# A change to a kernel

A Trainium2 kernel in Tile for eight cores. Each change is traced through the code before it is run; then its result is given, and at the end why.

## The reference

~~~python
import numpy as np
import jax
import jax.numpy as jnp
def _softmax(x, axis=-1):
    return jax.nn.softmax(x, axis=axis)
def _gelu(x):
    return jax.nn.gelu(x, approximate=True)
def _silu(x):
    return jax.nn.silu(x)
def _sigmoid(x):
    return jax.nn.sigmoid(x)
def _layernorm(x, axis=-1, eps=1e-5):
    m = jnp.mean(x, axis=axis, keepdims=True)
    v = jnp.var(x, axis=axis, keepdims=True)
    return (x - m) / jnp.sqrt(v + eps)
def _scatter_add(tgt, idx, src, axis=0):
    return tgt.at[idx].add(src)
def _segment_sum(src, seg, n):
    return jax.ops.segment_sum(src, seg, n)
kernel_name = 'mk_conv_seq_d1_conv_nchw256_175c51'
def setup_float32(seed: int = 0):
    np.random.seed(seed)
    _w = jnp.asarray
    def _rec_inputs():
        import jax
        import jax.numpy as jnp
        _gk = jax.random.key(0)
        x = 7.22e-05 + 1 * jax.random.normal(jax.random.fold_in(_gk, 1), (8, 256, 64, 64), jnp.float32)
        return x
    x = _rec_inputs()
    def _L0_conv_setup():
        import jax, jax.numpy as jnp
        import numpy as np
        from jax import lax
        C = 256
        BN_EPS = 1e-05
        key = jax.random.key(0)
        ks = jax.random.split(key, 8)
        N, H, W = (8, 64, 64)
        x = jax.random.normal(ks[0], (N, C, H, W), dtype=jnp.float32)
        wh = jax.random.normal(ks[1], (C, C), dtype=jnp.float32) * 0.02
        bh = jnp.zeros((C,), dtype=jnp.float32)
        ww = jax.random.normal(ks[2], (C, C), dtype=jnp.float32) * 0.02
        bw = jnp.zeros((C,), dtype=jnp.float32)
        conv_k = jax.random.normal(ks[3], (C, C, 3, 3), dtype=jnp.float32) * 0.02
        bn_w = jnp.ones((C,), dtype=jnp.float32)
        bn_b = jnp.zeros((C,), dtype=jnp.float32)
        bn_mean = jnp.zeros((C,), dtype=jnp.float32)
        bn_var = jnp.ones((C,), dtype=jnp.float32)
        gamma = jax.random.uniform(ks[4], (1,), dtype=jnp.float32)
        return {'x': x, 'wh': wh, 'bh': bh, 'ww': ww, 'bw': bw, 'conv_k': conv_k, 'bn_w': bn_w, 'bn_b': bn_b, 'bn_mean': bn_mean, 'bn_var': bn_var, 'gamma': gamma}
    _L0_conv_all = _L0_conv_setup()
    _L0_conv_in = {k: v for k, v in _L0_conv_all.items() if k in ('wh', 'bh', 'ww', 'bw', 'conv_k', 'bn_w', 'bn_b', 'bn_mean', 'bn_var', 'gamma', )}
    del _L0_conv_all
    return {
        "x": x,
        "L0_conv_wh": _L0_conv_in["wh"],
        "L0_conv_bh": _L0_conv_in["bh"],
        "L0_conv_ww": _L0_conv_in["ww"],
        "L0_conv_bw": _L0_conv_in["bw"],
        "L0_conv_conv_k": _L0_conv_in["conv_k"],
        "L0_conv_bn_w": _L0_conv_in["bn_w"],
        "L0_conv_bn_b": _L0_conv_in["bn_b"],
        "L0_conv_bn_mean": _L0_conv_in["bn_mean"],
        "L0_conv_bn_var": _L0_conv_in["bn_var"],
        "L0_conv_gamma": _L0_conv_in["gamma"],
    }
def reference_float32(x, L0_conv_wh, L0_conv_bh, L0_conv_ww, L0_conv_bw, L0_conv_conv_k, L0_conv_bn_w, L0_conv_bn_b, L0_conv_bn_mean, L0_conv_bn_var, L0_conv_gamma):
    import jax
    import jax.numpy as jnp
    def _L0_conv_ref(x, wh, bh, ww, bw, conv_k, bn_w, bn_b, bn_mean, bn_var, gamma):
        import jax, jax.numpy as jnp
        import numpy as np
        from jax import lax
        C = 256
        BN_EPS = 1e-05
        N, Cc, H, W = x.shape
        x_h = jnp.transpose(x, (0, 3, 1, 2)).reshape(N * W, Cc, H)
        x_w = jnp.transpose(x, (0, 2, 1, 3)).reshape(N * H, Cc, W)
        xh_ = jnp.transpose(jnp.mean(x, axis=3), (0, 2, 1)) @ wh.T + bh
        xw_ = jnp.transpose(jnp.mean(x, axis=2), (0, 2, 1)) @ ww.T + bw
        att_h = jax.nn.softmax(jnp.matmul(x_h, jnp.tile(xh_, (W, 1, 1))), axis=-1)
        att_w = jax.nn.softmax(jnp.matmul(x_w, jnp.tile(xw_, (H, 1, 1))), axis=-1)
        out_h = jnp.transpose(jnp.matmul(att_h, x_h).reshape(N, W, Cc, H), (0, 2, 3, 1))
        out_w = jnp.transpose(jnp.matmul(att_w, x_w).reshape(N, H, Cc, W), (0, 2, 1, 3))
        out = gamma[0] * (out_h + out_w) + x
        y = lax.conv_general_dilated(out, conv_k, (1, 1), ((1, 1), (1, 1)), dimension_numbers=('NCHW', 'OIHW', 'NCHW'))
        inv = bn_w / jnp.sqrt(bn_var + BN_EPS)
        y = y * inv[:, None, None] + (bn_b - bn_mean * inv)[:, None, None]
        return jax.nn.relu(y)
    def _gn(v, G=32, eps=1e-5):
        B_, C_, H_, W_ = v.shape
        g = v.reshape(B_, G, C_ // G, H_, W_)
        m = jnp.mean(g, axis=(2, 3, 4), keepdims=True)
        s = jnp.var(g, axis=(2, 3, 4), keepdims=True)
        return ((g - m) / jnp.sqrt(s + eps)).reshape(v.shape)
    def _ln_c(v, eps=1e-6):
        m = jnp.mean(v, axis=1, keepdims=True)
        s = jnp.var(v, axis=1, keepdims=True)
        return (v - m) / jnp.sqrt(s + eps)
    def _ln_t(v, eps=1e-5):
        m = jnp.mean(v, axis=-1, keepdims=True)
        s = jnp.var(v, axis=-1, keepdims=True)
        return (v - m) / jnp.sqrt(s + eps)
    def _to_tokens(v):
        B_, C_, H_, W_ = v.shape
        return v.reshape(B_, C_, H_ * W_).transpose(0, 2, 1)
    def _from_tokens(t, like):
        B_, C_, H_, W_ = like.shape
        return t.transpose(0, 2, 1).reshape(B_, C_, H_, W_)
    x = _L0_conv_ref(x, L0_conv_wh, L0_conv_bh, L0_conv_ww, L0_conv_bw, L0_conv_conv_k, L0_conv_bn_w, L0_conv_bn_b, L0_conv_bn_mean, L0_conv_bn_var, L0_conv_gamma)
    return x
_drawn_inputs = setup_float32
def setup_float32(seed=0):
    import zlib
    import numpy as np
    out = dict(_drawn_inputs(seed))
    spreads = {'L0_conv_bh': (0.0, 0.703),
     'L0_conv_bw': (0.0, 0.629),
     'L0_conv_bn_w': (1.0, 0.2),
     'L0_conv_bn_b': (0.0, 0.1),
     'L0_conv_bn_mean': (0.0, 0.1),
     'L0_conv_bn_var': (1.0, 0.2)}
    factors = {'L0_conv_wh': 8.0, 'L0_conv_ww': 8.0}
    for name, (base, spread) in spreads.items():
        noise = np.random.default_rng([zlib.crc32(name.encode()), seed]).standard_normal(out[name].shape)
        drawn = base * np.exp(spread * noise) if base else spread * noise
        out[name] = jnp.asarray(drawn.astype(out[name].dtype))
    for name, factor in factors.items():
        out[name] = (out[name] * factor).astype(out[name].dtype)
    return out
def setup_inputs():
    return {k: jnp.asarray(v).astype(jnp.bfloat16) for k, v in setup_float32(0).items()}
def reference(**inputs):
    out = reference_float32(**{k: v.astype(jnp.float32) for k, v in inputs.items()})
    return jax.tree.map(lambda v: v.astype(jnp.bfloat16), out)
~~~

## The kernel

This version passes the check below.

~~~python
import concourse.tile as tile
from concourse import mybir, bass
from concourse.libnrt import PhysicalAddress, logical_to_physical_core_id, get_dma_mask_from_physical
BF = mybir.dt.bfloat16
F32 = mybir.dt.float32
ACT = mybir.ActivationFunctionType
ALU = mybir.AluOpType
AX = mybir.AxisListType
CH = [(0, 4), (4, 4)] + [(8 * k, 8) for k in range(1, 7)] + [(56, 4), (60, 4)]
SHIFT = 64.0
P = 128
def input_shard_spec():
    return {"x": (("core_a", "core_b", "hbm"), None, None, None)}
def kernel(tc, ins, outs):
    nc = tc.nc
    x = ins["x"]
    out = outs[0]
    with tc.sbuf_pool(name="keep", bufs=1) as keep, tc.sbuf_pool(name="evac", bufs=2) as evac:
        stag = attention(tc, nc, ins, x, keep, evac)
        gather(tc, nc, out, stag)
def attention(tc, nc, ins, x, keep, evac):
    with (
        tc.sbuf_pool(name="att", bufs=1) as att,
        tc.sbuf_pool(name="work", bufs=3) as work,
    ):
        ident = keep.tile([P, P], BF, name="ident")
        acc = keep.tile([P, 2, 66, 66], BF, name="acc")
        V = keep.tile([P, 4, 2, 66, 32], BF, name="V")
        zh = V[:].rearrange("p t b h w -> p (t b h w)")[:, 0:8192].rearrange("p (b h w) -> p b h w", b=2, h=64)
        wT = keep.tile([P, 2, 3, 4, 256], BF, name="wT")
        bnp = keep.tile([P, 4, 2], F32, name="bnp")
        bnsc = keep.tile([P, 2, 2], F32, name="bnsc")
        stag = [keep.tile([P, 2, n * 64], BF, name=f"stag{k}") for k, (_, n) in enumerate(CH)]
        xr = att.tile([P, 2, 64, 64], BF, name="xr")
        xp = att.tile([P, 2, 65, 66], BF, name="xp")
        xwT = att.tile([P, 32, 256], BF, name="xwT")
        xhT = att.tile([P, 32, 256], BF, name="xhT")
        wraw = att.tile([P, 2, 2, 256], BF, name="wraw")
        wlT = att.tile([P, 2, 2, 256], BF, name="wlT")
        braw = att.tile([1, 2, 256], BF, name="braw")
        bctr = att.tile([1, 2, 256], BF, name="bctr")
        bsum = att.tile([1, 2], F32, name="bsum")
        wsum = att.tile([P, 2, 2], F32, name="wsum")
        ones1 = att.tile([1, P], BF, name="ones1")
        msk = att.tile([P, 2, 2], F32, name="msk")
        mean0 = att.tile([P, 64], BF, name="mean0")
        meand = att.tile([P, 2, 2, P], BF, name="meand")
        mine = [att.tile([P, 256], BF, name=f"mine{t}") for t in range(2)]
        every = [att.tile([P, 8, 256], BF, name=f"every{t}") for t in range(2)]
        xg = [att.tile([P, 8, 2, 256], BF, name=f"xg{t}") for t in range(2)]
        rall = att.tile([P, 64, 2, 2], F32, name="rall")
        gam_b = att.tile([P, 1], BF, name="gam_b")
        gam = att.tile([P, 1], F32, name="gam")
        ck = att.tile([P, 2, 2304], BF, name="ck")
        bnb = att.tile([P, 4, 2], BF, name="bnb")
        xv = x[0].rearrange("(b p) h w -> p b h w", p=P)
        nc.scalar.dma_start(out=wraw[:, 0], in_=ins["L0_conv_wh"].rearrange("(b p) c -> p b c", p=P))
        nc.scalar.dma_start(out=gam_b[:], in_=ins["L0_conv_gamma"][None, :].to_broadcast([P, 1]))
        for cb in range(2):
            for hh in range(2):
                nc.sync.dma_start(out=xr[:, cb, hh * 32:(hh + 1) * 32, :], in_=xv[:, cb, hh * 32:(hh + 1) * 32, :])
        nc.sync.dma_start(out=wraw[:, 1], in_=ins["L0_conv_ww"].rearrange("(b p) c -> p b c", p=P))
        nc.sync.dma_start(out=ck[:], in_=ins["L0_conv_conv_k"].rearrange("(b p) c i j -> p b (c i j)", p=P))
        nc.gpsimd.memset(ident[:], 0.0)
        nc.gpsimd.affine_select(out=ident[:], in_=ident[:], compare_op=ALU.not_equal, fill=1.0, base=0,
                                pattern=[[-1, P]], channel_multiplier=1)
        nc.gpsimd.dma_start(out=braw[:, 0], in_=ins["L0_conv_bh"][None, :])
        nc.gpsimd.dma_start(out=braw[:, 1], in_=ins["L0_conv_bw"][None, :])
        warm = att.tile([P, 1], F32, name="warm")
        nc.vector.memset(warm[:], 0.0)
        nc.scalar.activation(out=warm[:], in_=warm[:], func=ACT.Exp)
        nc.vector.memset(ones1[:], 1.0)
        nc.gpsimd.memset(xp[:, :, 64:65, :], 1.0)
        nc.gpsimd.memset(xp[:, :, :, 64:66], 1.0)
        nc.gpsimd.tensor_copy(out=gam[:], in_=gam_b[:])
        eo = lambda ap, e: ap.rearrange("c h (s e) -> c h s e", e=2)[:, :, :, e]
        def xpmul(cb):
            for e in range(2):
                nc.scalar.mul(out=xp[:, cb, 0:64, 32 - 32 * e:64 - 32 * e], in_=eo(xr[:, cb], e), mul=gam[:])
        def late_pool():
            for t, nm in enumerate(("L0_conv_bn_w", "L0_conv_bn_b", "L0_conv_bn_mean", "L0_conv_bn_var")):
                nc.gpsimd.dma_start(out=bnb[:, t], in_=ins[nm].rearrange("(b p) -> p b", p=P))
            nc.gpsimd.memset(acc[:, :, 0:1, :], 0.0)
            nc.gpsimd.memset(acc[:, :, 65:66, :], 0.0)
            nc.gpsimd.memset(acc[:, :, 1:65, 0:1], 0.0)
            nc.gpsimd.memset(acc[:, :, 1:65, 65:66], 0.0)
            for cb in range(2):
                for e in range(2):
                    nc.gpsimd.tensor_copy(out=acc[:, cb, 1:65, 33 - 32 * e:65 - 32 * e], in_=eo(xr[:, cb], e))
            bn()
        def bn():
            nc.gpsimd.tensor_copy(out=bnp[:], in_=bnb[:])
            std = att.tile([P, 2], F32, name="std")
            half = att.tile([P, 2], F32, name="half")
            tmpb = att.tile([P, 2], F32, name="tmpb")
            nc.gpsimd.memset(half[:], -0.5)
            nc.gpsimd.tensor_scalar(out=std[:], in0=bnp[:, 3], scalar1=1e-5, scalar2=None, op0=ALU.add)
            nc.gpsimd.tensor_tensor(out=std[:], in0=std[:], in1=half[:], op=ALU.pow)
            nc.gpsimd.tensor_tensor(out=bnsc[:, 0], in0=bnp[:, 0], in1=std[:], op=ALU.mult)
            nc.gpsimd.tensor_tensor(out=tmpb[:], in0=bnp[:, 2], in1=bnsc[:, 0], op=ALU.mult)
            nc.gpsimd.tensor_tensor(out=bnsc[:, 1], in0=bnp[:, 1], in1=tmpb[:], op=ALU.subtract)
        with tc.psum_pool(name="pS", bufs=3) as pS, tc.psum_pool(name="pO", bufs=2) as pO:
            def wtrans(t):
                pt = pS.tile([P, 2, 256], BF, name="pt", tag="S")
                for ob in range(2):
                    for cb in range(2):
                        nc.tensor.transpose(pt[:, cb, ob * P:(ob + 1) * P], wraw[:, t, ob, cb * P:(cb + 1) * P], ident[:])
                return pt
            def wprep(t, pt):
                nc.vector.reduce_sum(out=wsum[:, t], in_=pt[:], axis=AX.X)
                nc.vector.tensor_scalar(out=wsum[:, t], in0=wsum[:, t], scalar1=-1.0 / 256, scalar2=None, op0=ALU.mult)
                for cb in range(2):
                    nc.vector.tensor_scalar(out=wlT[:, t, cb], in0=pt[:, cb], scalar1=wsum[:, t, cb:cb + 1], scalar2=1.0 / 64,
                                            op0=ALU.add, op1=ALU.mult)
            src_w = lambda cb, p: xr[:, cb, 2 * p:2 * p + 2, :]
            src_h = lambda cb, p: xr[:, cb].rearrange("c h (q w) -> c (h q) w", q=2)[:, :, p]
            def xpose(dst, g, cb, src, eng):
                pt = pO.tile([P, 8, P], BF, name="ptx", tag="O")
                for k in range(8):
                    nc.tensor.transpose(pt[:, k], src(cb, g * 8 + k), ident[:])
                eng(out=dst[:, g * 8:(g + 1) * 8, cb * P:(cb + 1) * P], in_=pt[:])
            def lin(t):
                pl = pO.tile([P, 256], F32, name="pl", tag="O")
                nc.tensor.matmul(pl[:], lhsT=ones1[:], rhs=bctr[:, t], start=True, stop=False)
                for cb in range(2):
                    nc.tensor.matmul(pl[:], lhsT=meand[:, t, cb], rhs=wlT[:, t, cb], start=False, stop=cb == 1)
                nc.scalar.copy(out=mine[t][:], in_=pl[:])
            def mask(t, r0, r1):
                for q in range(2):
                    nc.vector.tensor_scalar(out=xg[t][:, r0:r1, q], in0=every[t][:, r0:r1], scalar1=msk[:, t, q:q + 1], scalar2=None, op0=ALU.mult)
            md0 = lambda cb: meand[:, 0, cb].rearrange("c (h q) -> c h q", q=2)
            md1 = lambda cb: meand[:, 1, cb].rearrange("c (q w) -> c q w", q=2)
            MS = {mybir.EngineType.PE, mybir.EngineType.DVE, mybir.EngineType.Activation, mybir.EngineType.Pool}
            with (
                nc.allow_low_precision(reason="means feed a bf16 matmul"),
                tc.collective(replica_groups=[list(range(8))], shared_outs=[e[:] for e in every], sems=2) as cc,
                tc.manual_schedule(engines=MS),
            ):
                ph = pS.tile([P, 2, 64], F32, name="ph", tag="S")
                pmh = ph[:]
                def hsum(cb, hh):
                    for r in range(hh * 32, hh * 32 + 32):
                        nc.tensor.matmul(pmh[:, cb], lhsT=ident[:], rhs=xr[:, cb, r, :], start=r == 0, stop=r == 63)
                def wsum8(hh):
                    pm = pS.tile([P, 256], F32, name="pm", tag="S")
                    for k in range(8):
                        nc.tensor.matmul(pm[:], lhsT=ident[:], rhs=xr[:, 1, hh * 32:(hh + 1) * 32, k * 8:(k + 1) * 8], start=k == 0, stop=k == 7)
                    return pm
                def wred(hh, pm):
                    nc.vector.reduce_sum(out=md0(1)[:, hh * 32:(hh + 1) * 32],
                                         in_=pm[:].rearrange("p (h w) -> p h w", w=8).unsqueeze(2).to_broadcast([P, 32, 2, 8]), axis=AX.X)
                for q in range(2):
                    nc.vector.reduce_sum(out=msk[:, 0, q:q + 1], in_=ident[:].rearrange("p (h q) -> p q h", q=2)[:, q], axis=AX.X)
                    nc.vector.reduce_sum(out=msk[:, 1, q:q + 1], in_=ident[:, q * 64:(q + 1) * 64], axis=AX.X)
                hsum(0, 0)
                pt0 = wtrans(0)
                for t in range(2):
                    nc.scalar.activation(out=bctr[:, t], in_=braw[:, t], func=ACT.Copy, scale=-1.0 / 256, accum_out=bsum[:, t:t + 1])
                for t in range(2):
                    nc.scalar.activation(out=bctr[:, t], in_=braw[:, t], func=ACT.Identity, bias=bsum[:, t:t + 1])
                nc.vector.reduce_sum(out=mean0[:, 0:32], in_=xr[:, 0, 0:32, :], axis=AX.X)
                hsum(0, 1)
                nc.vector.reduce_sum(out=mean0[:, 32:64], in_=xr[:, 0, 32:64, :], axis=AX.X)
                xpmul(0)
                xpose(xhT, 0, 0, src_h, nc.scalar.copy)
                nc.vector.tensor_copy(out=md0(0), in_=mean0[:].unsqueeze(2).to_broadcast([P, 64, 2]))
                wprep(0, pt0)
                pm0 = wsum8(0)
                wred(0, pm0)
                pm1 = wsum8(1)
                wred(1, pm1)
                lin(0)
                n = cc.remote_dma_broadcast_einops(every[0][:], mine[0][:], remote_sem=cc.sems[0], repeat="R p f -> S p R f")
                cc.wait_inc(cc.sems[0], n, acquire=[every[0][:]])
                xpose(xhT, 1, 0, src_h, nc.vector.tensor_copy)
                xpose(xhT, 0, 1, src_h, nc.vector.tensor_copy)
                xpose(xhT, 1, 1, src_h, nc.vector.tensor_copy)
                xpmul(1)
                pt1 = wtrans(1)
                hsum(1, 0)
                hsum(1, 1)
                wprep(1, pt1)
                mask(0, 0, 1)
                for cb in range(2):
                    nc.vector.tensor_copy(out=md1(cb), in_=pmh[:, cb].unsqueeze(1).to_broadcast([P, 2, 64]))
                lin(1)
                n = cc.remote_dma_broadcast_einops(every[1][:], mine[1][:], remote_sem=cc.sems[1], repeat="R p f -> S p R f")
                late_pool()
                cc.wait_inc(cc.sems[1], n, acquire=[every[1][:]])
                mask(0, 1, 8)
            nbat = [0]
            perm = lambda w: (w // 2) + (0 if w % 2 else 32)
            def batch(t, srcT, p, q):
                st = 8 if t == 0 else 4
                rr = p % 8 if t == 0 else (2 * p + q) % 8
                i0 = p + 32 * q if t == 0 else 2 * p + q
                ps = pS.tile([P, 2, 2, 256], F32, name="ps", tag="S")
                for jb in range(2):
                    nc.tensor.matmul(ps[:, jb], lhsT=xg[t][:, rr, q, jb * P:(jb + 1) * P], rhs=srcT[:, p:p + st + 1:st, :], start=True, stop=True)
                A = work.tile([P, 2, 2, 256], BF, name="A")
                nc.scalar.activation(out=A[:], in_=ps[:], func=ACT.Exp, bias=-SHIFT, scale=1.0)
                po = pO.tile([P, 2, 2, 65], F32, name="po", tag="O")
                for k in range(2):
                    idx = i0 + 8 * k
                    for ib in range(2):
                        for jb in range(2):
                            rhs = xp[:, jb, 0:65, perm(idx)] if t == 0 else xp[:, jb, idx, 0:65]
                            nc.tensor.matmul(po[:, k, ib], lhsT=A[:, jb, k, ib * P:(ib + 1) * P], rhs=rhs, start=jb == 0, stop=jb == 1)
                r = rall[:, nbat[0]]
                nbat[0] += 1
                nc.vector.reciprocal(out=r, in_=po[:, :, :, 64])
                rb = r.unsqueeze(3).to_broadcast([P, 2, 2, 64])
                if t == 0:
                    c0 = perm(i0)
                    d = zh[:, :, :, c0:c0 + 5:4].rearrange("c b h k -> c k b h")
                    nc.vector.tensor_tensor(out=d, in0=po[:, :, :, 0:64], in1=rb, op=ALU.mult)
                else:
                    z = work.tile([P, 2, 2, 64], BF, name="z")
                    nc.vector.tensor_tensor(out=z[:], in0=po[:, :, :, 0:64], in1=rb, op=ALU.mult)
                    d = acc[:, :, 1 + i0:1 + i0 + 9:8, 1:65].rearrange("c b k w -> c k b w")
                    nc.gpsimd.tensor_tensor(out=d, in0=d, in1=z[:], op=ALU.add)
            def prep_w(cib, kh):
                pt = pO.tile([P, 3, 256], BF, name="ptw", tag="O")
                for k in range(3):
                    for cob in range(2):
                        src = ck[:, cob].rearrange("p (c t) -> p c t", t=9)[:, cib * P:(cib + 1) * P, 3 * kh + k]
                        nc.tensor.transpose(pt[:, k, cob * P:(cob + 1) * P], src, ident[:])
                w = wT[:, cib, kh]
                g1 = work.tile([P, 256], BF, name="g1")
                e = work.tile([P, 256], F32, name="e")
                nc.vector.tensor_copy(out=w[:, 0:4:3], in_=pt[:, 0:3:2])
                nc.vector.tensor_copy(out=g1[:], in_=pt[:, 1])
                nc.gpsimd.tensor_tensor(out=e[:], in0=w[:, 0], in1=w[:, 3], op=ALU.add)
                nc.gpsimd.tensor_tensor(out=w[:, 1], in0=e[:], in1=g1[:], op=ALU.add)
                nc.gpsimd.tensor_tensor(out=w[:, 2], in0=e[:], in1=g1[:], op=ALU.subtract)
            def addh(b):
                nc.vector.tensor_tensor(out=acc[:, :, 16 * b + 1:16 * b + 17, 1:65], in0=acc[:, :, 16 * b + 1:16 * b + 17, 1:65],
                                        in1=zh[:, :, 16 * b:16 * b + 16, :], op=ALU.add)
            def vt(tap, r0, r1):
                d = [acc[:, :, r0:r1, o:o + 32] for o in (0, 33, 1, 34)]
                a, b, op = ((0, 2, ALU.subtract), (1, 2, ALU.add), (2, 1, ALU.subtract), (1, 3, ALU.subtract))[tap]
                nc.vector.tensor_tensor(out=V[:, tap, :, r0:r1, :], in0=d[a], in1=d[b], op=op)
            def conv(ch):
                r0, nr = CH[ch]
                for cob in range(2):
                    pq = pS.tile([P, 4, 8, 32], F32, name="pq", tag="S")
                    for tap in (1, 2, 0, 3):
                        for n in range(6):
                            cib, kh = divmod(n, 3)
                            nc.tensor.matmul(pq[:, tap, 0:nr], lhsT=wT[:, cib, kh, tap, cob * P:(cob + 1) * P],
                                             rhs=V[:, tap, cib, r0 + kh:r0 + kh + nr, :], start=n == 0, stop=n == 5)
                    s12 = evac.tile([P, 2, 8, 32], F32, name="s12")
                    y = evac.tile([P, 2, 8, 32], F32, name="y")
                    nc.scalar.mul(out=s12[:, :, 0:nr], in_=pq[:, 1:3, 0:nr], mul=0.5)
                    nc.vector.tensor_tensor(out=y[:, 0, 0:nr], in0=s12[:, 0, 0:nr], in1=s12[:, 1, 0:nr], op=ALU.add)
                    nc.vector.tensor_tensor(out=y[:, 1, 0:nr], in0=s12[:, 0, 0:nr], in1=s12[:, 1, 0:nr], op=ALU.subtract)
                    nc.vector.tensor_tensor(out=y[:, 0, 0:nr], in0=y[:, 0, 0:nr], in1=pq[:, 0, 0:nr], op=ALU.add)
                    nc.vector.tensor_tensor(out=y[:, 1, 0:nr], in0=y[:, 1, 0:nr], in1=pq[:, 3, 0:nr], op=ALU.subtract)
                    nc.scalar.activation(out=stag[ch][:, cob].rearrange("p (s e) -> p e s", e=2), in_=y[:, :, 0:nr].rearrange("p e a b -> p e (a b)"),
                                         func=ACT.Relu, bias=bnsc[:, 1, cob:cob + 1], scale=bnsc[:, 0, cob:cob + 1])
            xh = [lambda g=g, cb=cb: xpose(xhT, g, cb, src_h, nc.vector.tensor_copy) for g in (2, 3) for cb in range(2)]
            xw = [lambda g=g, cb=cb: xpose(xwT, g, cb, src_w, nc.vector.tensor_copy) for g in range(4) for cb in range(2)]
            preps = [lambda cib=cib, kh=kh: prep_w(cib, kh) for cib in range(2) for kh in range(3)]
            side = dict(zip((2, 5, 8, 11, 14, 17, 20, 23, 26, 29, 32, 35, 38, 41, 44, 47, 50, 53),
                            xh + preps[0:2] + xw[0:2] + preps[2:4] + xw[2:4] + preps[4:5] + xw[4:6] + preps[5:6] + xw[6:8]))
            side[21] = lambda: mask(1, 0, 4)
            side[27] = lambda: mask(1, 4, 8)
            for b in range(4):
                side[33 + 2 * b - (b == 3)] = lambda b=b, f=side.get(33 + 2 * b - (b == 3)): (f and f(), addh(b))
            for b in range(3):
                for tap in range(4):
                    side[41 + 8 * b + tap] = lambda b=b, tap=tap, f=side.get(41 + 8 * b + tap): (f and f(), vt(tap, 16 * b + (b > 0), 16 * b + 17))
            nb = 0
            for t, p, q in [(0, p, q) for p in [*range(0, 8), *range(16, 24)] for q in range(2)] + \
                    [(1, b * 8 + p, q) for b in range(4) for p in range(4) for q in range(2)]:
                batch(t, xwT if t else xhT, p, q)
                nb += 1
                if nb in side:
                    side[nb]()
            conv(0)
            for tap in range(4):
                vt(tap, 49, 66)
            for ch in range(1, len(CH)):
                conv(ch)
    return stag
def gather(tc, nc, out, stag):
    with tc.sbuf_pool(name="recvp", bufs=1, side=None) as rp:
        recv = [rp.tile([P, 7, 2, n * 64], BF, name=f"recv{k}") for k, (_, n) in enumerate(CH)]
        with tc.collective(replica_groups=[list(range(8))], shared_outs=[r[:] for r in recv], sems=len(CH)) as cc:
            for arm in tc.SwitchCoreId([mybir.EngineType.Pool], n=128):
                r = arm.logical % 8
                n = arm.node_id_4
                if r == 0:
                    cc.wait_entry_barrier(synchronizes=[q[:] for q in recv])
                    continue
                dst = logical_to_physical_core_id(arm.logical - r, n)
                pa = PhysicalAddress.from_phys(dst, node_id=n)
                mask = get_dma_mask_from_physical(int(arm) % 128, dst)
                for k in range(len(CH)):
                    cc.remote_dma(recv[k][:, r - 1], stag[k][:], remote_sem=cc.sems[k], pid=pa.pnc, routing_id=pa.rid, dma_engine_mask=mask)
            for arm in tc.SwitchCoreId([mybir.EngineType.Pool, mybir.EngineType.SP], n=128):
                r = arm.logical % 8
                if r:
                    continue
                n = arm.node_id_4
                ninc = sum(bin(get_dma_mask_from_physical(logical_to_physical_core_id(arm.logical + s, n), int(arm) % 128)).count("1") for s in range(1, 8))
                for k in range(len(CH)):
                    cc.wait_inc(cc.sems[k], ninc, acquire=[recv[k][:]])
                    for s in range(8):
                        src = stag[k][:] if s == 0 else recv[k][:, s - 1]
                        nc.sync.dma_start(out=out[s].rearrange("(b p) h w -> p b (h w)", p=P)[:, :, CH[k][0] * 64:(CH[k][0] + CH[k][1]) * 64], in_=src)
~~~

## The check

Each version is built for the chip and then run in the instruction-level simulator with its race detector on. The run must end, and the outputs must be finite and agree with the reference within bounds. A version can fail by a data race, a semaphore race, a deadlock, NaN or inf, wrong values, a read of memory that it has not written, or a refusal by the build. The simulator fills memory that was never written with NaN and refuses most reads of bytes that still belong to an earlier tile. Tile gives a tile its slot at its first write; tiles of one tag take their slots in the order in which the code first writes them, while other ready work may be reordered; a deadlock over slots is found when the kernel is built. The race detector takes semaphore waits and drains, with what follows from them, as order. Queue order serves between TensorE's matmuls and transposes, except in the row-tile case below; on another engine it does not order a compute instruction's write after an earlier compute instruction's read, whatever the distance. It also counts as data races, when nothing orders them, two engines on one PSUM bank and 32-partition quadrant, reads included; two matmuls from different row tiles of one tiling mode into one bank and quadrant; and two Pool instructions in which different Q7 cores both read or both write the same 16 partitions, the cores being counted from each operand's start partition. A wait on an engine's compute instruction covers its earlier compute instructions. Most reads of SBUF or PSUM bytes last written under another tensor's name are refused, padding included.

## Change 1, to the kernel above

~~~diff
--- before.py
+++ after.py
@@ -25,8 +25,8 @@
     ):
         ident = keep.tile([P, P], BF, name="ident")
         acc = keep.tile([P, 2, 66, 66], BF, name="acc")
-        V = keep.tile([P, 4, 2, 66, 32], BF, name="V")
-        zh = V[:].rearrange("p t b h w -> p (t b h w)")[:, 0:8192].rearrange("p (b h w) -> p b h w", b=2, h=64)
+        V = keep.tile([P, 66, 4, 2, 32], BF, name="V")
+        zh = V[:].rearrange("p h t b w -> p (h t b w)")[:, 34 * 256:34 * 256 + 8192].rearrange("p (b h w) -> p b h w", b=2, h=64)
         wT = keep.tile([P, 2, 3, 4, 256], BF, name="wT")
         bnp = keep.tile([P, 4, 2], F32, name="bnp")
         bnsc = keep.tile([P, 2, 2], F32, name="bnsc")
@@ -56,6 +56,8 @@
         xv = x[0].rearrange("(b p) h w -> p b h w", p=P)
         nc.scalar.dma_start(out=wraw[:, 0], in_=ins["L0_conv_wh"].rearrange("(b p) c -> p b c", p=P))
         nc.scalar.dma_start(out=gam_b[:], in_=ins["L0_conv_gamma"][None, :].to_broadcast([P, 1]))
+        nc.sync.dma_start(out=braw[:, 0], in_=ins["L0_conv_bh"][None, :])
+        nc.sync.dma_start(out=braw[:, 1], in_=ins["L0_conv_bw"][None, :])
         for cb in range(2):
             for hh in range(2):
                 nc.sync.dma_start(out=xr[:, cb, hh * 32:(hh + 1) * 32, :], in_=xv[:, cb, hh * 32:(hh + 1) * 32, :])
@@ -64,8 +66,6 @@
         nc.gpsimd.memset(ident[:], 0.0)
         nc.gpsimd.affine_select(out=ident[:], in_=ident[:], compare_op=ALU.not_equal, fill=1.0, base=0,
                                 pattern=[[-1, P]], channel_multiplier=1)
-        nc.gpsimd.dma_start(out=braw[:, 0], in_=ins["L0_conv_bh"][None, :])
-        nc.gpsimd.dma_start(out=braw[:, 1], in_=ins["L0_conv_bw"][None, :])
         warm = att.tile([P, 1], F32, name="warm")
         nc.vector.memset(warm[:], 0.0)
         nc.scalar.activation(out=warm[:], in_=warm[:], func=ACT.Exp)
@@ -188,17 +188,23 @@
                 late_pool()
                 cc.wait_inc(cc.sems[1], n, acquire=[every[1][:]])
                 mask(0, 1, 8)
-            nbat = [0]
             perm = lambda w: (w // 2) + (0 if w % 2 else 32)
-            def batch(t, srcT, p, q):
+            bat = [(0, p, q) for p in [*range(0, 8), *range(16, 24)] for q in range(2)] + \
+                [(1, b * 8 + p, q) for b in range(4) for p in range(4) for q in range(2)]
+            As = {}
+            def score(n):
+                t, p, q = bat[n]
                 st = 8 if t == 0 else 4
                 rr = p % 8 if t == 0 else (2 * p + q) % 8
-                i0 = p + 32 * q if t == 0 else 2 * p + q
                 ps = pS.tile([P, 2, 2, 256], F32, name="ps", tag="S")
                 for jb in range(2):
-                    nc.tensor.matmul(ps[:, jb], lhsT=xg[t][:, rr, q, jb * P:(jb + 1) * P], rhs=srcT[:, p:p + st + 1:st, :], start=True, stop=True)
-                A = work.tile([P, 2, 2, 256], BF, name="A")
+                    nc.tensor.matmul(ps[:, jb], lhsT=xg[t][:, rr, q, jb * P:(jb + 1) * P], rhs=(xwT if t else xhT)[:, p:p + st + 1:st, :], start=True, stop=True)
+                A = As[n] = work.tile([P, 2, 2, 256], BF, name="A")
                 nc.scalar.activation(out=A[:], in_=ps[:], func=ACT.Exp, bias=-SHIFT, scale=1.0)
+            def weigh(n):
+                t, p, q = bat[n]
+                A = As.pop(n)
+                i0 = p + 32 * q if t == 0 else 2 * p + q
                 po = pO.tile([P, 2, 2, 65], F32, name="po", tag="O")
                 for k in range(2):
                     idx = i0 + 8 * k
@@ -206,8 +212,7 @@
                         for jb in range(2):
                             rhs = xp[:, jb, 0:65, perm(idx)] if t == 0 else xp[:, jb, idx, 0:65]
                             nc.tensor.matmul(po[:, k, ib], lhsT=A[:, jb, k, ib * P:(ib + 1) * P], rhs=rhs, start=jb == 0, stop=jb == 1)
-                r = rall[:, nbat[0]]
-                nbat[0] += 1
+                r = rall[:, n]
                 nc.vector.reciprocal(out=r, in_=po[:, :, :, 64])
                 rb = r.unsqueeze(3).to_broadcast([P, 2, 2, 64])
                 if t == 0:
@@ -233,13 +238,13 @@
                 nc.gpsimd.tensor_tensor(out=e[:], in0=w[:, 0], in1=w[:, 3], op=ALU.add)
                 nc.gpsimd.tensor_tensor(out=w[:, 1], in0=e[:], in1=g1[:], op=ALU.add)
                 nc.gpsimd.tensor_tensor(out=w[:, 2], in0=e[:], in1=g1[:], op=ALU.subtract)
-            def addh(b):
-                nc.vector.tensor_tensor(out=acc[:, :, 16 * b + 1:16 * b + 17, 1:65], in0=acc[:, :, 16 * b + 1:16 * b + 17, 1:65],
-                                        in1=zh[:, :, 16 * b:16 * b + 16, :], op=ALU.add)
+            def addh(r0):
+                nc.vector.tensor_tensor(out=acc[:, :, r0 + 1:r0 + 9, 1:65], in0=acc[:, :, r0 + 1:r0 + 9, 1:65],
+                                        in1=zh[:, :, r0:r0 + 8, :], op=ALU.add)
             def vt(tap, r0, r1):
                 d = [acc[:, :, r0:r1, o:o + 32] for o in (0, 33, 1, 34)]
                 a, b, op = ((0, 2, ALU.subtract), (1, 2, ALU.add), (2, 1, ALU.subtract), (1, 3, ALU.subtract))[tap]
-                nc.vector.tensor_tensor(out=V[:, tap, :, r0:r1, :], in0=d[a], in1=d[b], op=op)
+                nc.vector.tensor_tensor(out=V[:, r0:r1, tap].rearrange("p h b w -> p b h w"), in0=d[a], in1=d[b], op=op)
             def conv(ch):
                 r0, nr = CH[ch]
                 for cob in range(2):
@@ -248,7 +253,7 @@
                         for n in range(6):
                             cib, kh = divmod(n, 3)
                             nc.tensor.matmul(pq[:, tap, 0:nr], lhsT=wT[:, cib, kh, tap, cob * P:(cob + 1) * P],
-                                             rhs=V[:, tap, cib, r0 + kh:r0 + kh + nr, :], start=n == 0, stop=n == 5)
+                                             rhs=V[:, r0 + kh:r0 + kh + nr, tap, cib, :], start=n == 0, stop=n == 5)
                     s12 = evac.tile([P, 2, 8, 32], F32, name="s12")
                     y = evac.tile([P, 2, 8, 32], F32, name="y")
                     nc.scalar.mul(out=s12[:, :, 0:nr], in_=pq[:, 1:3, 0:nr], mul=0.5)
@@ -265,23 +270,28 @@
                             xh + preps[0:2] + xw[0:2] + preps[2:4] + xw[2:4] + preps[4:5] + xw[4:6] + preps[5:6] + xw[6:8]))
             side[21] = lambda: mask(1, 0, 4)
             side[27] = lambda: mask(1, 4, 8)
+            def also(n, f):
+                g = side.get(n)
+                side[n] = (lambda: (g(), f())) if g else f
             for b in range(4):
-                side[33 + 2 * b - (b == 3)] = lambda b=b, f=side.get(33 + 2 * b - (b == 3)): (f and f(), addh(b))
-            for b in range(3):
-                for tap in range(4):
-                    side[41 + 8 * b + tap] = lambda b=b, tap=tap, f=side.get(41 + 8 * b + tap): (f and f(), vt(tap, 16 * b + (b > 0), 16 * b + 17))
-            nb = 0
-            for t, p, q in [(0, p, q) for p in [*range(0, 8), *range(16, 24)] for q in range(2)] + \
-                    [(1, b * 8 + p, q) for b in range(4) for p in range(4) for q in range(2)]:
-                batch(t, xwT if t else xhT, p, q)
-                nb += 1
-                if nb in side:
-                    side[nb]()
-            conv(0)
+                for hh in range(2):
+                    also((32, 33, 36, 37, 42, 43, 49, 50)[2 * b + hh], lambda b=b, hh=hh: addh(16 * b + 8 * hh))
             for tap in range(4):
-                vt(tap, 49, 66)
-            for ch in range(1, len(CH)):
-                conv(ch)
+                also(42 + 3 * tap, lambda tap=tap: vt(tap, 0, 17))
+            with tc.manual_schedule(engines=MS):
+                for n in range(3):
+                    score(n)
+                for n in range(64):
+                    weigh(n)
+                    if n + 3 < 64:
+                        score(n + 3)
+                    if n + 1 in side:
+                        side[n + 1]()
+                for ch in range(len(CH)):
+                    conv(ch)
+                    if ch in (0, 2, 4):
+                        for tap in range(4):
+                            vt(tap, 17 + 8 * ch, 33 + 8 * ch + (ch == 4))
     return stag
 def gather(tc, nc, out, stag):
     with tc.sbuf_pool(name="recvp", bufs=1, side=None) as rp:
~~~

### Trace

1. Hunks in order.
 - V becomes `[P, 66, 4, 2, 32]`, and `zh` moves to its flat elements 8704 to 16895.
 - The two `braw` loads move from `nc.gpsimd` to `nc.sync`.
 - `batch` splits into `score(n)` (pS tag "S", work tag "A") and `weigh(n)` (pO tag "O", `rall[:, n]`), with `bat` and `As`.
 - `addh` takes 8 rows instead of 16.
 - `vt` and `conv` use the new V indexing.
 - The `side` table is extended through `also`.
 - The main loop scores three batches ahead, conv and vt interleave, and all of it sits in a second `tc.manual_schedule(engines=MS)`.

2. Layout of V. One row is 4*2*32 = 256 elements, and 66*256 = 16896, the old size. `34 * 256 + 8192` = 16896, so `zh` ends exactly at V's end and covers V rows 34 to 65. The split `b=2, h=64` leaves w = 64. `zh` is still a view of V, so both names are one tensor. No out-of-bounds access and no space growth.

3. Does an early vt overwrite live `zh` data? `also(42 + 3 * tap, ... vt(tap, 0, 17))` writes V rows 0 to 16, disjoint from 34 to 65. After conv(0) come rows 17 to 32, also disjoint. After conv(2) come rows 33 to 48, the first overlap. The last reader of `zh` is `addh(56)` at side 50, inside the batch loop and before any conv. It runs on VectorE, as vt does. VectorE issue order does not order a write after an earlier read for the detector, so a dependency on V must supply it; both accesses go through V with overlapping ranges, which Tile's access history covers. Closed.

4. Which V rows does each conv need? conv reads `r0 + kh : r0 + kh + nr`, that is r0 to r0+nr+1.
 - ch 0 reads 0 to 5 and ch 1 reads 4 to 9, from vt(0,17).
 - ch 2 (8,8) reads 8 to 17; row 17 comes from the vt after ch 0, range 17 to 33.
 - ch 3 reads 16 to 25. ch 4 (24,8) reads 24 to 33; row 33 comes from the vt after ch 2, range 33 to 49.
 - ch 5 reads 32 to 41. ch 6 (40,8) reads 40 to 49; row 49 comes from the vt after ch 4, range 49 to 33+32+1 = 66.
 - ch 7 reads 48 to 57, ch 8 (56,4) 56 to 61, ch 9 (60,4) 60 to 65.

 Every row is written, by code placed before its reader.

5. Is acc final when vt reads it? t=1 batches 32 to 39 have i0 = 0 to 7 and write rows 1+i0 and 9+i0, so rows 1 to 16 are complete after weigh(39), count 40. addh for b=0 falls at counts 32 and 33; weigh(31), the last writer of `zh`, precedes count 32. vt(0,17) begins at count 42. At 42 `also` first has addh(32), then vt, so neither is lost. For b=1, 2, 3 addh falls at 36/37, 42/43 and 49/50, all before the convs. Rows 0 and 65 are memset in `late_pool`. Addition order differs only in bf16 rounding. The pieces `r0 + 1 : r0 + 9` for r0 = 0, 8, ..., 56 tile rows 1 to 64 once each.

6. Does scoring ahead read data not yet produced? In trip n, `score(n + 3)` is emitted before `side[n+1]`, so sides up to n have run.
 - score(16) in trip 13 needs xhT groups 2 and 3 (p=16 and 24); those sides are 2, 5, 8, 11. Met.
 - score(32) in trip 29 needs xwT group 0 (sides 20, 23) and xg[1] (21, 27). Met.
 - score(40) in trip 37 needs group 1: sides 32, 35. Met.
 - score(48) in trip 45 needs group 2: sides 41, 44. Met by one trip.
 - score(56) in trip 53 needs group 3: sides 50, 53. Side 53 runs at the end of trip 52, so it is met exactly.

 score(0) to score(2) read xg[0] rows 0 and 1: row 0 from `mask(0, 0, 1)`, row 1 from `mask(0, 1, 8)`, both emitted earlier. `xhT` groups 0 and 1 have both blocks emitted earlier too.

7. Slots for A, 3 buffers. Before trip 0, A0, A1, A2 hold all three. weigh(0) emits its matmuls on A0, then score(3) writes A3, which needs A0 free; its last readers are earlier in PE order. Had score(n+3) stood before weigh(n), the queue would lock. It does not. In the last trips, `n + 3 < 64` stops at score(63) in trip 60, and weigh(61) to weigh(63) pop the remaining entries.

8. PSUM. ps is 2*2*256*4 = 4096 bytes, two banks, times 3 = 6. The O tag's largest tile is ptx at 2048 bytes, two slots = 2 banks. The total is 8, unchanged. ps(n+3) takes ps(n)'s slot, freed by exp(n), whose A slot was freed by weigh(n-3), earlier again. po, ptx and ptw are each emptied by VectorE copies or multiplies emitted before the second next O tile. pq takes S slots after the final exps.

9. Can fixed order cause a hang? Every wait found points to an earlier-emitted instruction: exp after scores, weigh after exp, VectorE normalisation after weigh, Pool add after z, vt after addh and Pool, conv after vt and prep_w. prep_w(1,2) runs at side 47, before conv(0). Since all engines follow one emission order, there is no cycle. conv(0)'s y operations stand before vt(17,33) on VectorE, but they wait only on conv(0), whose rows come from side vts. What `manual_schedule` does internally is not printed; the first use takes the same argument and also spans PE, DVE, Activation and Pool.

10. Are the operands legal? vt's output is p, then b (step 32), h (step 256), w: three free dimensions, like the `acc` inputs and the Pool `d` view. The partition stays dim 0, as the Trainium skill's SBUF page requires. Conv's moving operand is [P, nr, 32] with step 256, at most 256 columns into 1 KiB of one bank; two taps share a bank, but groups run one after the other, so a later `start` clears only bits of finished groups, which the PSUM page allows. All start partitions are 0, so neither mixed quadrants nor Pool core shifts arise.

11. The braw move. `[1, 256]` bf16 to bf16 has no cast, accumulate or transpose, so issue from SP is allowed under the DMA page. The ACT readers of `braw` come later and depend on it. The Pool queue loses only those DMAs; no wait went with them.

12. Python details. `also` binds g per call; its lambdas bind `b`, `hh` and `tap` by default argument. conv's inner `n` is local. The rebinding of outer `n` follows its last use in `wait_inc`. `rall[:, n]` runs 0 to 63, its full size.

13. Weighing: no fault was found. The riskiest accesses are score(56) reading xwT group 3, closed by side 53 running at the end of trip 52, and vt(33,49) over `zh`, closed by `addh` ending at side 50. The residual risk is the builder's treatment of a second manual schedule. The forecast is a pass.

Verdict before the run: it passes the check (chance of passing: 88 in 100).

### Result

The version passed the check.

## Why change 1 passed

A near version gave wrong values:

~~~text
AssertionError: relative error 1.436072e-01 > 2e-2
assert 0.14360716466837023 < 0.02
~~~

From that version to this one:

~~~diff
--- before.py
+++ after.py
@@ -26,6 +26,6 @@
         ident = keep.tile([P, P], BF, name="ident")
         acc = keep.tile([P, 2, 66, 66], BF, name="acc")
-        V = keep.tile([P, 4, 2, 66, 32], BF, name="V")
-        zh = V[:].rearrange("p t b h w -> p (t b h w)")[:, 0:8192].rearrange("p (b h w) -> p b h w", b=2, h=64)
+        V = keep.tile([P, 66, 4, 2, 32], BF, name="V")
+        zh = V[:].rearrange("p h t b w -> p (h t b w)")[:, 34 * 256:34 * 256 + 8192].rearrange("p (b h w) -> p b h w", b=2, h=64)
         wT = keep.tile([P, 2, 3, 4, 256], BF, name="wT")
         bnp = keep.tile([P, 4, 2], F32, name="bnp")
@@ -245,5 +245,5 @@
                 d = [acc[:, :, r0:r1, o:o + 32] for o in (0, 33, 1, 34)]
                 a, b, op = ((0, 2, ALU.subtract), (1, 2, ALU.add), (2, 1, ALU.subtract), (1, 3, ALU.subtract))[tap]
-                nc.vector.tensor_tensor(out=V[:, tap, :, r0:r1, :], in0=d[a], in1=d[b], op=op)
+                nc.vector.tensor_tensor(out=V[:, r0:r1, tap].rearrange("p h b w -> p b h w"), in0=d[a], in1=d[b], op=op)
             def conv(ch):
                 r0, nr = CH[ch]
@@ -254,5 +254,5 @@
                             cib, kh = divmod(n, 3)
                             nc.tensor.matmul(pq[:, tap, 0:nr], lhsT=wT[:, cib, kh, tap, cob * P:(cob + 1) * P],
-                                             rhs=V[:, tap, cib, r0 + kh:r0 + kh + nr, :], start=n == 0, stop=n == 5)
+                                             rhs=V[:, r0 + kh:r0 + kh + nr, tap, cib, :], start=n == 0, stop=n == 5)
                     s12 = evac.tile([P, 2, 8, 32], F32, name="s12")
                     y = evac.tile([P, 2, 8, 32], F32, name="y")
~~~

`zh` borrows V's bytes, and the change starts `vt(tap, 0, 17)` at counts 42, 45, 48 and 51, while `addh` still reads `zh` until count 50. Together with the new layout of V, the line that keeps this right is `zh = V[:].rearrange("p h t b w -> p (h t b w)")[:, 34 * 256:34 * 256 + 8192]`. With rows outermost, V rows 0 to 16 are elements 0 to 4351, below 8704.

The near version had `V = keep.tile([P, 4, 2, 66, 32]...)` with `zh` in elements 0 to 8191. There tap 0's vt at count 42 writes elements 0 to 543 and 2112 to 2655. The second range is `zh` block 0, row 33 to the first 32 columns of row 41. `addh(32)` stands before it at count 42, but `addh(40)` comes at 43, so it adds V differences for all of row 40 and half of row 41: 96 elements per partition. Tap 1 at 45 hits rows 35 to 43 of block 1, already added. Both accesses go through V on VectorE and stand in this order in the code, so the run ended in finite wrong numbers, `relative error 1.436072e-01`, and no race was reported.

The kernel before the change used the same old layout safely: its `addh` calls ended at 38, its vt began at 41. The rule comes from the code: a borrowed view must be dead where its bytes are rewritten.

On a chip. No chip run of this version is shown, and a pass in the simulator leaves that open.

The trace in hindsight. The forecast was right. Step 3 decided it: V rows 0 to 16 against V rows 34 to 65, which `zh` covers, with `addh(56)` at count 50 before every conv-time vt. It closes the very risk the near version failed on. Counts in steps 4 to 6 and 8 recompute: slices cover V rows 0 to 65, score(56) in trip 53 follows side 53 in trip 52, PSUM takes 8 banks. Step 7's counterfactual "the queue would lock" is unsupported: PE's weigh(0) would need exp(0), the matmuls of score(3) a PSUM slot that exp(0) frees, and exp(3) on ScalarE the A slot that weigh(0) frees, while weigh(0) does not wait for exp(3); nothing printed shows a cycle. Not run. Step 9's "all engines follow one emission order" rested on the unprinted `manual_schedule`; the pass shows that this build does not hang, not what order `manual_schedule` imposes.

To carry over. When a change moves writes of a buffer earlier while another view of it is still being read, convert both to flat element ranges for each write and compare the write's position with the last read of those elements; a safe row range in one layout can overlap in another.
